# Attention row-max matmuls and reductions run seventeen rows ahead of the exponent rows instead of sixteen

A Trainium2 kernel in raw Bass, reviewed for correctness before it was run.

## The reference

~~~python
import numpy as np
import jax
import jax.numpy as jnp
def _softmax(x, axis=-1):
    return jax.nn.softmax(x, axis=axis)
def _gelu(x):
    return jax.nn.gelu(x, approximate=True)
def _silu(x):
    return jax.nn.silu(x)
def _sigmoid(x):
    return jax.nn.sigmoid(x)
def _layernorm(x, axis=-1, eps=1e-05):
    m = jnp.mean(x, axis=axis, keepdims=True)
    v = jnp.var(x, axis=axis, keepdims=True)
    return (x - m) / jnp.sqrt(v + eps)
def _scatter_add(tgt, idx, src, axis=0):
    return tgt.at[idx].add(src)
def _segment_sum(src, seg, n):
    return jax.ops.segment_sum(src, seg, n)
kernel_name = 'mk_seq_postln_d1_jaxref_r8_c66989'
def setup_inputs(seed: int=0):
    np.random.seed(seed)
    _w = jnp.asarray
    def _L0_attn_setup():
        import jax, jax.numpy as jnp
        import numpy as np
        D_MODEL = 128
        N_HEADS = 16
        D_HEAD = D_MODEL // N_HEADS
        M_SLOPE = 0.5
        BATCH = 2
        SEQ = 256
        def _alibi_bias(n_heads, seq_len, m, dtype):
            slopes = m ** jnp.arange(n_heads, dtype=dtype)
            pos = jnp.arange(seq_len, dtype=dtype)
            dist = jnp.abs(pos[:, None] - pos[None, :])
            return -dist[None, :, :] * slopes[:, None, None]
        key = jax.random.key(seed)
        k1, k2, k3 = jax.random.split(key, 3)
        x = jax.random.normal(k1, (BATCH, SEQ, D_MODEL), dtype=jnp.float32)
        qkv_w = jax.random.normal(k2, (3 * D_MODEL, D_MODEL), dtype=jnp.float32) * (1.0 / np.sqrt(D_MODEL))
        qkv_b = jnp.zeros((3 * D_MODEL,), dtype=jnp.float32)
        out_w = jax.random.normal(k3, (D_MODEL, D_MODEL), dtype=jnp.float32) * (1.0 / np.sqrt(D_MODEL))
        out_b = jnp.zeros((D_MODEL,), dtype=jnp.float32)
        return {'x': x, 'qkv_w': qkv_w, 'qkv_b': qkv_b, 'out_w': out_w, 'out_b': out_b}
    _L0_attn_in = _L0_attn_setup()
    def _L0_ffn_setup():
        import jax, jax.numpy as jnp
        import numpy as np
        S_LEN, BATCH, HIDDEN = (256, 2, 128)
        N_HEADS, N_KV = (16, 8)
        N_EXP, TOP_K, CAP_F = (8, 2, 1.25)
        FFN = 512
        HEAD_DIM = HIDDEN // N_HEADS
        Q_PER_KV = N_HEADS // N_KV
        EPS = 1e-05
        NEG = -1000000000.0
        def _ln(x, w, b):
            mu = jnp.mean(x, -1, keepdims=True)
            var = jnp.var(x, -1, keepdims=True)
            return (x - mu) * jax.lax.rsqrt(var + EPS) * w + b
        def _forward(hidden_states, ln1_weight, ln1_bias, ln2_weight, ln2_bias, qkv_weight, proj_weight, router_weight, moe_w1, moe_w2):
            S, B, H = hidden_states.shape
            ln1 = _ln(hidden_states, ln1_weight, ln1_bias)
            qkv = (ln1 @ qkv_weight.T).reshape(S, B, N_KV, (Q_PER_KV + 2) * HEAD_DIM)
            q_dim = Q_PER_KV * HEAD_DIM
            q = qkv[..., :q_dim].reshape(S, B, N_HEADS, HEAD_DIM)
            k = jnp.repeat(qkv[..., q_dim:q_dim + HEAD_DIM], Q_PER_KV, axis=2)
            v = jnp.repeat(qkv[..., q_dim + HEAD_DIM:], Q_PER_KV, axis=2)
            scores = jnp.einsum('sbhd,tbhd->bhst', q, k) / jnp.sqrt(jnp.float32(HEAD_DIM))
            causal = jnp.tril(jnp.ones((S, S), bool))
            attn = jax.nn.softmax(jnp.where(causal[None, None], scores, NEG), axis=-1)
            attn_out = jnp.einsum('bhst,tbhd->sbhd', attn, v).reshape(S, B, H)
            hidden_after_attn = hidden_states + attn_out @ proj_weight.T
            x = _ln(hidden_after_attn, ln2_weight, ln2_bias).reshape(-1, H)
            N = S * B
            probs = jax.nn.softmax(x.astype(jnp.float32) @ router_weight, axis=-1)
            top_p, top_i = jax.lax.top_k(probs, TOP_K)
            top_p = top_p / jnp.sum(top_p, -1, keepdims=True)
            flat_exp = top_i.reshape(-1)
            order = jnp.argsort(flat_exp)
            sorted_exp = flat_exp[order]
            counts = jnp.bincount(sorted_exp, length=N_EXP)
            offsets = jnp.concatenate([jnp.zeros((1,), counts.dtype), jnp.cumsum(counts)])
            within = jnp.arange(N * TOP_K) - offsets[sorted_exp]
            cap = int(np.ceil(N * TOP_K / N_EXP * CAP_F))
            keep = within < cap
            slot = jnp.where(keep, sorted_exp * cap + within, N_EXP * cap)
            tok_id = order // TOP_K
            padded_tokens = jnp.zeros((N_EXP * cap + 1, H), x.dtype).at[slot].set(x[tok_id])[:-1]
            padded_probs = jnp.zeros((N_EXP * cap + 1,), jnp.float32).at[slot].set(top_p.reshape(-1)[order])[:-1]
            padded_ids = jnp.zeros((N_EXP * cap + 1,), jnp.int32).at[slot].set(tok_id.astype(jnp.int32))[:-1]
            exp_in = padded_tokens.reshape(N_EXP, cap, H)
            act = jax.nn.gelu(jnp.einsum('ech,ehf->ecf', exp_in, moe_w1), approximate=False)
            exp_out = jnp.einsum('ecf,efh->ech', act, moe_w2).reshape(N_EXP * cap, H)
            weighted = exp_out * padded_probs[:, None].astype(exp_out.dtype)
            moe = jnp.zeros((N, H), exp_out.dtype).at[padded_ids].add(weighted)
            return hidden_after_attn + moe.reshape(S, B, H)
        ks = jax.random.split(jax.random.key(seed), 6)
        qkv_out = N_KV * (Q_PER_KV + 2) * HEAD_DIM
        sc = 0.02
        return {'hidden_states': jax.random.normal(ks[0], (S_LEN, BATCH, HIDDEN), jnp.float32), 'ln1_weight': jnp.ones((HIDDEN,), jnp.float32), 'ln1_bias': jnp.zeros((HIDDEN,), jnp.float32), 'ln2_weight': jnp.ones((HIDDEN,), jnp.float32), 'ln2_bias': jnp.zeros((HIDDEN,), jnp.float32), 'qkv_weight': jax.random.normal(ks[1], (qkv_out, HIDDEN), jnp.float32) * sc, 'proj_weight': jax.random.normal(ks[2], (HIDDEN, HIDDEN), jnp.float32) * sc, 'router_weight': jax.random.normal(ks[3], (HIDDEN, N_EXP), jnp.float32) * sc, 'moe_w1': jax.random.normal(ks[4], (N_EXP, HIDDEN, FFN), jnp.float32) * sc, 'moe_w2': jax.random.normal(ks[5], (N_EXP, FFN, HIDDEN), jnp.float32) * sc}
    _L0_ffn_in = _L0_ffn_setup()
    _d = {'L0_attn_x': _L0_attn_in['x'], 'L0_attn_qkv_w': _L0_attn_in['qkv_w'], 'L0_attn_qkv_b': _L0_attn_in['qkv_b'], 'L0_attn_out_w': _L0_attn_in['out_w'], 'L0_attn_out_b': _L0_attn_in['out_b'], 'L0_ffn_ln1_weight': _L0_ffn_in['ln1_weight'], 'L0_ffn_ln1_bias': _L0_ffn_in['ln1_bias'], 'L0_ffn_ln2_weight': _L0_ffn_in['ln2_weight'], 'L0_ffn_ln2_bias': _L0_ffn_in['ln2_bias'], 'L0_ffn_qkv_weight': _L0_ffn_in['qkv_weight'], 'L0_ffn_proj_weight': _L0_ffn_in['proj_weight'], 'L0_ffn_router_weight': _L0_ffn_in['router_weight'], 'L0_ffn_moe_w1': _L0_ffn_in['moe_w1'], 'L0_ffn_moe_w2': _L0_ffn_in['moe_w2']}
    _x0 = _d['L0_attn_x']
    _d['L0_attn_x'] = jax.random.normal(jax.random.fold_in(jax.random.key(seed), 1), (2, 1024, 128), dtype=_x0.dtype)
    del _x0
    return _d
def reference(L0_attn_x, L0_attn_qkv_w, L0_attn_qkv_b, L0_attn_out_w, L0_attn_out_b, L0_ffn_ln1_weight, L0_ffn_ln1_bias, L0_ffn_ln2_weight, L0_ffn_ln2_bias, L0_ffn_qkv_weight, L0_ffn_proj_weight, L0_ffn_router_weight, L0_ffn_moe_w1, L0_ffn_moe_w2):
    def _L0_attn_ref(x, qkv_w, qkv_b, out_w, out_b):
        import jax, jax.numpy as jnp
        import numpy as np
        D_MODEL = 128
        N_HEADS = 16
        D_HEAD = D_MODEL // N_HEADS
        M_SLOPE = 0.5
        BATCH = 2
        SEQ = 256
        def _alibi_bias(n_heads, seq_len, m, dtype):
            slopes = m ** jnp.arange(n_heads, dtype=dtype)
            pos = jnp.arange(seq_len, dtype=dtype)
            dist = jnp.abs(pos[:, None] - pos[None, :])
            return -dist[None, :, :] * slopes[:, None, None]
        batch, seq_len, d_model = x.shape
        qkv = x @ qkv_w.T + qkv_b
        qkv = qkv.reshape(batch, seq_len, N_HEADS, 3 * D_HEAD).transpose(0, 2, 1, 3)
        q, k, v = jnp.split(qkv, 3, axis=-1)
        scale = jnp.sqrt(jnp.asarray(D_HEAD, dtype=x.dtype))
        scores = jnp.einsum('bhid,bhjd->bhij', q, k) / scale
        scores = scores + _alibi_bias(N_HEADS, seq_len, M_SLOPE, x.dtype)[None]
        attn = jax.nn.softmax(scores, axis=-1)
        out = jnp.einsum('bhij,bhjd->bhid', attn, v)
        out = out.transpose(0, 2, 1, 3).reshape(batch, seq_len, d_model)
        return out @ out_w.T + out_b
    def _L0_ffn_ref(hidden_states, ln1_weight, ln1_bias, ln2_weight, ln2_bias, qkv_weight, proj_weight, router_weight, moe_w1, moe_w2):
        import jax, jax.numpy as jnp
        import numpy as np
        S_LEN, BATCH, HIDDEN = (256, 2, 128)
        N_HEADS, N_KV = (16, 8)
        N_EXP, TOP_K, CAP_F = (8, 2, 1.25)
        FFN = 512
        HEAD_DIM = HIDDEN // N_HEADS
        Q_PER_KV = N_HEADS // N_KV
        EPS = 1e-05
        NEG = -1000000000.0
        def _ln(x, w, b):
            mu = jnp.mean(x, -1, keepdims=True)
            var = jnp.var(x, -1, keepdims=True)
            return (x - mu) * jax.lax.rsqrt(var + EPS) * w + b
        def _forward(hidden_states, ln1_weight, ln1_bias, ln2_weight, ln2_bias, qkv_weight, proj_weight, router_weight, moe_w1, moe_w2):
            S, B, H = hidden_states.shape
            ln1 = _ln(hidden_states, ln1_weight, ln1_bias)
            qkv = (ln1 @ qkv_weight.T).reshape(S, B, N_KV, (Q_PER_KV + 2) * HEAD_DIM)
            q_dim = Q_PER_KV * HEAD_DIM
            q = qkv[..., :q_dim].reshape(S, B, N_HEADS, HEAD_DIM)
            k = jnp.repeat(qkv[..., q_dim:q_dim + HEAD_DIM], Q_PER_KV, axis=2)
            v = jnp.repeat(qkv[..., q_dim + HEAD_DIM:], Q_PER_KV, axis=2)
            scores = jnp.einsum('sbhd,tbhd->bhst', q, k) / jnp.sqrt(jnp.float32(HEAD_DIM))
            causal = jnp.tril(jnp.ones((S, S), bool))
            attn = jax.nn.softmax(jnp.where(causal[None, None], scores, NEG), axis=-1)
            attn_out = jnp.einsum('bhst,tbhd->sbhd', attn, v).reshape(S, B, H)
            hidden_after_attn = hidden_states + attn_out @ proj_weight.T
            x = _ln(hidden_after_attn, ln2_weight, ln2_bias).reshape(-1, H)
            N = S * B
            probs = jax.nn.softmax(x.astype(jnp.float32) @ router_weight, axis=-1)
            top_p, top_i = jax.lax.top_k(probs, TOP_K)
            top_p = top_p / jnp.sum(top_p, -1, keepdims=True)
            flat_exp = top_i.reshape(-1)
            order = jnp.argsort(flat_exp)
            sorted_exp = flat_exp[order]
            counts = jnp.bincount(sorted_exp, length=N_EXP)
            offsets = jnp.concatenate([jnp.zeros((1,), counts.dtype), jnp.cumsum(counts)])
            within = jnp.arange(N * TOP_K) - offsets[sorted_exp]
            cap = int(np.ceil(N * TOP_K / N_EXP * CAP_F))
            keep = within < cap
            slot = jnp.where(keep, sorted_exp * cap + within, N_EXP * cap)
            tok_id = order // TOP_K
            padded_tokens = jnp.zeros((N_EXP * cap + 1, H), x.dtype).at[slot].set(x[tok_id])[:-1]
            padded_probs = jnp.zeros((N_EXP * cap + 1,), jnp.float32).at[slot].set(top_p.reshape(-1)[order])[:-1]
            padded_ids = jnp.zeros((N_EXP * cap + 1,), jnp.int32).at[slot].set(tok_id.astype(jnp.int32))[:-1]
            exp_in = padded_tokens.reshape(N_EXP, cap, H)
            act = jax.nn.gelu(jnp.einsum('ech,ehf->ecf', exp_in, moe_w1), approximate=False)
            exp_out = jnp.einsum('ecf,efh->ech', act, moe_w2).reshape(N_EXP * cap, H)
            weighted = exp_out * padded_probs[:, None].astype(exp_out.dtype)
            moe = jnp.zeros((N, H), exp_out.dtype).at[padded_ids].add(weighted)
            return hidden_after_attn + moe.reshape(S, B, H)
        return _forward(hidden_states, ln1_weight, ln1_bias, ln2_weight, ln2_bias, qkv_weight, proj_weight, router_weight, moe_w1, moe_w2)
    x = L0_attn_x
    x = _layernorm(x + _L0_attn_ref(x, L0_attn_qkv_w, L0_attn_qkv_b, L0_attn_out_w, L0_attn_out_b), axis=-1)
    x = _layernorm(x + _L0_ffn_ref(x, L0_ffn_ln1_weight, L0_ffn_ln1_bias, L0_ffn_ln2_weight, L0_ffn_ln2_bias, L0_ffn_qkv_weight, L0_ffn_proj_weight, L0_ffn_router_weight, L0_ffn_moe_w1, L0_ffn_moe_w2), axis=-1)
    return x
_drawn_inputs = setup_inputs
def setup_inputs(seed=0):
    import zlib
    import numpy as np
    out = dict(_drawn_inputs(seed))
    spreads = {'L0_attn_qkv_b': (0.0, 0.1),
     'L0_attn_out_b': (0.0, 0.1),
     'L0_ffn_ln1_weight': (1.0, 0.6),
     'L0_ffn_ln1_bias': (0.0, 0.8),
     'L0_ffn_ln2_weight': (1.0, 0.6),
     'L0_ffn_ln2_bias': (0.0, 0.8)}
    factors = {'L0_ffn_router_weight': 3.366, 'L0_ffn_moe_w1': 2.905, 'L0_ffn_moe_w2': 2.873}
    for name, (base, spread) in spreads.items():
        noise = np.random.default_rng([zlib.crc32(name.encode()), seed]).standard_normal(out[name].shape)
        drawn = base * np.exp(spread * noise) if base else spread * noise
        out[name] = jnp.asarray(drawn.astype(out[name].dtype))
    for name, factor in factors.items():
        out[name] = (out[name] * factor).astype(out[name].dtype)
    return out
~~~

## The kernel before

This version passed the check below.

Parts that the change does not touch are left out, as marked.

~~~python
from contextlib import ExitStack
import concourse.bass as bass
from concourse import mybir
F32 = mybir.dt.float32
BF16 = mybir.dt.bfloat16
U32 = mybir.dt.uint32
ALU = mybir.AluOpType
ACT = mybir.ActivationFunctionType
AX = mybir.AxisListType
P = 128
S = 2
N = 1024
D = 128
H = 16
DH = D // H
NB = N // P
NT = S * NB
HALF = N // 2
QUARTER = N // 4
RING = 3
WIDE_RING = 7
TURN_COLS = 32
GROUP = 4
KEPT = 2 * GROUP
SCALE = float(DH) ** -0.5
PARTS = 3
PRODUCTS = PARTS * PARTS * DH
ROW_ALIBI = PRODUCTS
ROW_MAX = ROW_ALIBI + 3 * NB
K_MAX = ROW_MAX
K_EXP = ROW_MAX + PARTS
SLOTS = 4
SAVED = (48, 16, 16, 48)
FIRST = 3
PIECE_BANK = (6, 0, 1, 5, 1, 2, 7, 0)
V_BANK = (2, 7, 6, 0)
TURN_BANK = (4, 5, 3, 4)
W_BANK, LATE_BANK = 3, 1
TC = 4
CHUNKS = NT // TC
LAST = CHUNKS - 1
PER_S = CHUNKS // S
UNITS_C = H // 2
UNITS = CHUNKS * UNITS_C
PAIRS_C = UNITS_C // 2
PAIRS = CHUNKS * PAIRS_C
HALVES = 2 * UNITS
HALVES_C = 2 * UNITS_C
EXPERTS = 8
TOP = 2
CAP = 640
CT = CAP // P
F = 512
FT = F // P
KV = 8
QKV = 256
EPS = 1e-5
LAST_BANKS = (6, 7, 2, 3, 4)
XW = D + 2
TO = D
WEIGHT = D + 1
SMALL_DMAS = 9
WEIGHT_DMAS = 4
FILLS = EXPERTS + TOP * NT // 8
SCATTERS = 4
LAST_GROUPS = ((0, 2), (2, 4), (4, 8), (8, 12), (12, 14), (14, 16))
(RECIP_A, RECIP_B, TURN, PROJECT, HID, STATS0, ROOT0, X1, L1, T1, QKV_MM, SCORE, EXP2, MIX, ATT_T, PROJECT2, HID2,
 STATS2, ROOT2, X2, T2, LOGITS, LESS_MAX, EXP_LOGITS, ROUTE_A, ROUTE_B, RANK, SLOT, SCATTER0, SCATTER1, SCATTER2,
 SCATTER3) = range(32)
STAGES = SCATTER3 + 1
ENTRIES = {PROJECT: 1, T1: 1, QKV_MM: 2, ATT_T: 1, PROJECT2: 1, T2: 1, LOGITS: 1, RANK: 1}
AT = (
    {RECIP_A: 3, RECIP_B: 4, TURN: 5, PROJECT: 6, HID: 6, STATS0: 6, ROOT0: 7, X1: 7, L1: 9, T1: 10, QKV_MM: 11, SCORE: 11,
     EXP2: 11, MIX: 11, ATT_T: 11, PROJECT2: 12, HID2: 12, STATS2: 12, ROOT2: 13, X2: 13, T2: 15, LOGITS: 16,
     LESS_MAX: 16, EXP_LOGITS: 17, ROUTE_A: 17, ROUTE_B: 18, RANK: 19, SLOT: 19, SCATTER0: 20, SCATTER1: 21,
     SCATTER2: 22, SCATTER3: 23},
    {RECIP_A: 3, RECIP_B: 4, TURN: 5, PROJECT: 6, HID: 6, STATS0: 6, ROOT0: 7, X1: 7, L1: 9, T1: 10, QKV_MM: 11, SCORE: 11,
     EXP2: 12, MIX: 12, ATT_T: 13, PROJECT2: 14, HID2: 14, STATS2: 14, ROOT2: 15, X2: 15},
)
TAIL = ([(stage, LAST - 1) for stage in range(T2, ROUTE_B + 1)]
        + [(RECIP_A, LAST), (RECIP_B, LAST), (TURN, LAST), (RANK, LAST - 1), (SLOT, LAST - 1)]
# ... lines 82 to 89 left out
def ring_places():
    exps, late, n, wide = {}, {}, 0, 0
    for half in range(HALVES):
        if half == HALVES - 4:
            wide = n
        for stage, c in hooks(half):
            if stage in ENTRIES:
                late[stage, c] = n
                n += ENTRIES[stage]
        for j in range(GROUP * (half % 2), GROUP * (half % 2) + GROUP):
            for e in range(2):
                exps[half // 2, j, e] = n
# ... lines 102 to 107 left out
EXP_PLACE, LATE_PLACE, WIDE = ring_places()
# ... lines 109 to 113 left out
TABLES = 2
def loads_by(m):
    return sum(5 - 4 * (k == 0) + (k % UNITS_C < SLOTS) for k in range(m % SLOTS, m + 1, SLOTS))
def body(nc, t):
    with ExitStack() as ctx:
        def sb(name, shape, dt=F32):
            return ctx.enter_context(nc.sbuf_tensor(name, shape, dt))
        def sem(name):
            return ctx.enter_context(nc.semaphore(name))
        ps = ctx.enter_context(nc.psum_tensor("ps", [P, 8, 512], F32))
# ... lines 124 to 136 left out
        bias_qk, bias_q_scaled = sb("bias_qk", [P, 2]), sb("bias_q_scaled", [P, 1])
        parts = sb("parts", [P, 4, PARTS, 512], BF16)
        v_all = sb("v_all", [P, S * H, NB, DH])
        q_stacks = sb("q_stacks", [K_EXP, SLOTS, N], BF16)
        k_stacks = sb("k_stacks", [K_EXP, SLOTS, 2, N], BF16)
        slope_eye = sb("slope_eye", [P, H, P], BF16)
        v_unit = sb("v_unit", [P, SLOTS, NB, 2, 32])
        distance = sb("distance", [P, P], BF16)
        row_max, max_rest = sb("row_max", [P, 2, NB]), sb("max_rest", [P, 2, NB])
# ... lines 146 to 197 left out
        ld_columns, bq_ready, b_added = sem("ld_columns"), sem("bq_ready"), sem("b_added")
        qk_ready, qf_ready, q1_ready, r1_ready, q2_ready, q3_ready = (
            sem("qk_ready"), sem("qf_ready"), sem("q1_ready"), sem("r1_ready"), sem("q2_ready"), sem("q3_ready"))
        rest_left, rest_middle, rest_low = sem("rest_left"), sem("rest_middle"), sem("rest_low")
        rest_saved, first_loaded = sem("rest_saved"), sem("first_loaded")
        loaded_direct = sem("loaded_direct")
        parts_saved = [sem(f"parts_saved{b}") for b in range(4)]
        v_ready, v_kept, v_zeros, v_ones = sem("v_ready"), sem("v_kept"), sem("v_zeros"), sem("v_ones")
        loaded = [sem(f"loaded{k}") for k in range(SLOTS)]
        max_loaded = [sem(f"max_loaded{k}") for k in range(SLOTS)]
        max_saved = [sem(f"max_saved{b}") for b in range(2)]
        v_copied = sem("v_copied")
# ... lines 210 to 242 left out
        E_ = EXPERTS
# ... lines 244 to 252 left out
        def turn_of(m):
            return m // SLOTS + 1
        def piece(y):
            s, k = y // 4, y % 4
# ... lines 257 to 259 left out
        def first_copies(y, e):
            c, half = piece(y)[1:]
            rows = slice(DH * head_of(0, e), DH * head_of(0, e) + DH)
            for i in range(PARTS):
                to = slice(PARTS * DH * i, PARTS * DH * (i + 1))
                if c == 0:
                    yield (q_stacks[to, 0, HALF * e:HALF * (e + 1)],
                           parts[rows, y, i, :].unsqueeze(1).broadcast_to([DH, PARTS, HALF]))
                else:
                    yield k_stacks[to, 0, e, HALF * half:HALF * (half + 1)], parts[rows, y, :, :]
# ... lines 270 to 285 left out
        def _(sp):
# ... lines 287 to 297 left out
            def first_stack(y):
                sp.wait_ge(q3_ready, y + 1)
                for out, src in first_copies(y, 1):
                    sp.dma_start(out, src).then_inc(loaded_direct, 16)
            def load_tables(m):
                slot, half, h = m % SLOTS, (m // UNITS_C) % 2, head_of(m, 0)
                sp.dma_start(k_stacks[ROW_ALIBI:ROW_MAX, slot, :, :],
                             t["c_alibi_k"][h:h + 3:2].rearrange("e r n -> r e n")).then_inc(loaded[slot], 16)
                if m % UNITS_C < SLOTS:
                    sp.dma_start(q_stacks[ROW_ALIBI:ROW_MAX, slot, :].rearrange("r (e n) -> r e n", e=2),
                                 t["c_alibi_q"][:, HALF * half:HALF * (half + 1)].unsqueeze(1).broadcast_to(
                                     [ROW_MAX - ROW_ALIBI, 2, HALF])).then_inc(loaded[slot], 16)
            def load_parts(m):
                slot, s, half = m % SLOTS, m // (2 * UNITS_C), (m // UNITS_C) % 2
                for e in range(2):
                    h = head_of(m, e)
                    sp.dma_start(q_stacks[0:PRODUCTS, slot, HALF * e:HALF * (e + 1)],
                                 q_dram[s, h, :, :, HALF * half:HALF * (half + 1)].rearrange(
                                     "p d n -> (p d) n").unsqueeze(1).broadcast_to([PARTS * DH, PARTS, HALF])
                                 ).then_inc(loaded[slot], 16)
                    sp.dma_start(k_stacks[0:PRODUCTS, slot, e, :],
                                 k_dram[s, h].rearrange("d p n -> (d p) n").unsqueeze(0).broadcast_to(
                                     [PARTS, PARTS * DH, N])).then_inc(loaded[slot], 16)
            def load_max(m):
                b = m % 2
                sp.wait_ge(max_swapped, m + 1)
                sp.dma_start(max_dram[b], max_turned[:, b, :]).then_inc(max_saved[b], 16)
                sp.wait_ge(max_saved[b], 16 * (m // 2) + 16)
                sp.dma_start(q_stacks[ROW_MAX:K_EXP, m % SLOTS, :].rearrange("a (i b r) -> a i b r", i=NB, b=4),
                             max_dram[b].rearrange("(b a i) r -> a i b r", b=4, a=4)[0:PARTS]
                             ).then_inc(max_loaded[m % SLOTS], 16)
            def send_out(p):
                sp.wait_ge(o_kept, p + 1)
# ... lines 331 to 346 left out
            load_max(0)
            for m in range(UNITS):
                if m % UNITS_C == 1 and m > UNITS_C:
                    load_heads(m // UNITS_C - 1, 0, PAIRS_C)
                if m + 3 < UNITS:
                    if m > 0:
                        sp.wait_ge(ring_full, EXP_PLACE[m - 1, NB - 1, 1] + 1)
                    if m + 3 == UNITS_C:
                        sp.wait_ge(parts_saved[3], SAVED[3])
                    if m + 3 == PER_S * UNITS_C:
                        sp.wait_ge(rest_saved, 16 * sum(1 if piece(y)[1] else PARTS for y in range(4, 8)))
                    load_tables(m + 3)
                    load_parts(m + 3)
                if m + 1 < UNITS:
                    load_max(m + 1)
                if m % 2 == 0 and m >= 2:
# ... lines 363 to 395 left out
        def _(pool):
            pool.dma_start(distance[:], t["c_distance"]).then_inc(ld_const, 16)
            pool.dma_start(slope_eye[:, 0:4, :], t["c_slope_eye"][0:4].rearrange("h p n -> p h n")).then_inc(ld_const, 16)
            pool.dma_start(k_stacks[ROW_MAX:K_EXP, :, :, :].rearrange("r k e n -> r (k e) n"),
                           t["c_minus"].unsqueeze(1).broadcast_to([PARTS, 2 * SLOTS, N])).then_inc(ld_const, 16)
            pool.dma_start(wo_nat[:], t["out_w"]).then_inc(late_w, 16)
            pool.dma_start(wq_nat[:], t["qkv_w2"].rearrange("(a p) d -> p a d", p=P)).then_inc(late_w, 16)
# ... lines 403 to 406 left out
            pool.wait_ge(v_zeros, 3)
            for k in range(SLOTS):
                r = k % 2
                pool.memset(v_unit[:, k, :, :, 16 + DH * r:16 + DH * (r + 1)], 1.0).then_inc(v_ones, 1)
            pool.wait_ge(v_ones, SLOTS)
            pool.wait_ge(late_w, 48)
            pool.tensor_copy(wo_order[:].rearrange("p (g r e) -> p g r e", g=PAIRS_C, e=2),
# ... lines 414 to 418 left out
            def split_rest(y):
# ... lines 420 to 434 left out
                if c == 0:
                    for i in range(PARTS):
                        pool.dma_start(q_dram[s, :, i, :, cols], parts[:, b, i, :]).then_inc(saved, 16)
                else:
                    pool.dma_start(k_dram[s, :, :, :, cols].rearrange("h d p n -> (h d) p n"),
                                   parts[:, b, :, :]).then_inc(saved, 16)
            def copy_v(m):
                slot, r, first = m % SLOTS, m % 2, m // (2 * UNITS_C) * H + head_of(m, 0)
                pool.tensor_copy(v_unit[:, slot, :, :, DH * r:DH * (r + 1)],
                                 v_all[:, first:first + 3:2, :, :].rearrange("p e j d -> p j e d")).then_inc(v_copied, 1)
# ... lines 445 to 521 left out
            def late(stage, c):
# ... lines 523 to 562 left out
                if SCATTER0 <= stage <= SCATTER3:
# ... lines 564 to 569 left out
                    for i in range(first, first + TOP * TC // SCATTERS):
                        k, j = i // TC, i % TC
                        pool.indirect_dma_start(
                            out=xd, out_offset=bass.IndirectOffsetOnAxis(ap=slot_u[c][:, k, j:j + 1], axis=0),
                            in_=row_of[k][:, TC * c + j, :], in_offset=None, bounds_check=E_ * CAP - 1,
                            oob_is_err=False).then_inc(scattered, 16)
            pool.wait_ge(v_kept, 2)
            copy_v(0)
            copy_v(1)
# ... lines 579 to 583 left out
            split_max(1)
            for m in range(UNITS):
                for stage, c in hooks(2 * m):
                    late(stage, c)
                if m + 3 < UNITS:
                    if m > 0:
                        pool.wait_ge(pv_done, NB * m)
                    copy_v(m + 3)
                fetch(m)
                for stage, c in hooks(2 * m + 1):
                    late(stage, c)
                if m + 2 < UNITS:
                    split_max(m + 2)
            for stage, c in TAIL:
# ... lines 598 to 611 left out
        def _(pe):
# ... lines 613 to 644 left out
            project(3)
            pe.wait_ge(qf_ready, 2)
            pe.wait_ge(x_kept[2], 1)
            project_v(2)
            pe.wait_ge(x_kept[3], 1)
            project_v(3)
            def first_work(i):
                if i in (3, 5, 7, 9):
                    y = 4 + (i - 3) // 2
                    if y == 4:
                        pe.wait_ge(qf_ready, 3)
                    if y in (5, 6, 7):
                        pe.wait_ge(v_kept, (1, 2, 4)[y - 5])
                    project(y)
                if i == 11:
                    pe.wait_ge(late_w, 48)
                    pe.wait_ge(wo_ordered, 1)
                    pe.wait_ge(qf_ready, 5)
                    pe.transpose(ps[:, LATE_BANK, 0:P], wo_order[:], ident[:])
                    for a in range(2):
                        pe.transpose(ps[:, LATE_BANK, (1 + a) * P:(2 + a) * P], wq_nat[:, a, :], ident[:])
                    pe.transpose(ps[:, LATE_BANK, 3 * P:4 * P], wp_nat[:], ident[:]).then_inc(late_turned, 1)
            def scores(out, lhs, rhs, m, e, blk, on_diagonal):
# ... lines 668 to 671 left out
                return mm
            def max_half(m, i, h):
                k, slot, e = NB * m + i, m % SLOTS, i // 4
                if h == 0 and k >= 2:
                    pe.wait_ge(mx_used, k - 1)
# ... lines 677 to 680 left out
            def ring_bank(n):
                if RING <= n < WIDE:
                    pe.wait_ge(ring_read, n - RING + 1)
                elif n == WIDE:
                    pe.wait_ge(mx_used, NB * UNITS)
                elif n >= WIDE + WIDE_RING - RING:
                    pe.wait_ge(ring_read, max(WIDE, n - WIDE_RING + 1))
                return ps[:, ring_of(n), :]
            def exp_half(m, j, e):
                slot = m % SLOTS
                scores(ring_bank(EXP_PLACE[m, j, e]), k_stacks[0:K_EXP, slot, e, P * j:P * (j + 1)],
                       q_stacks[0:K_EXP, slot, HALF * e:HALF * (e + 1)], m, e, j,
                       (m // UNITS_C) % 2 == j // 4).then_inc(ring_full, 1)
            def values(m, group):
                for j in range(GROUP * group, GROUP * (group + 1)):
                    if j == 0:
                        pe.wait_ge(v_copied, m + 1)
# ... lines 698 to 700 left out
                    for c in range(4):
                        mm = pe.matmul(ps_o[32 * c:32 * c + 32, :], v_unit[:, m % SLOTS, j, c // 2, :],
                                       probs[:, (NB * m + j) % KEPT, QUARTER * c:QUARTER * (c + 1)],
                                       start=(m % 2 == 0 and j == 0), stop=(m % 2 == 1 and j == NB - 1),
# ... lines 705 to 712 left out
                    out = ring_bank(n)
                    for j in range(TC):
                        mm = pe.matmul(out[:, j * P:(j + 1) * P], turned[:, b, j * P:(j + 1) * P], wo_t[:],
                                       start=True, stop=True)
                if stage == T1:
                    pe.wait_ge(l1_ready, c + 1)
                    out = ring_bank(n)
                    for j in range(TC):
                        mm = pe.transpose(out[:, j * P:(j + 1) * P], l1[:, j, :], ident[:])
                if stage == QKV_MM:
                    pe.wait_ge(ring_read, LATE_PLACE[T1, c] + 1)
                    for j in range(TC):
                        if j % 2 == 0:
                            out = ring_bank(n + j // 2)
                        mm = pe.matmul(out[:, (j % 2) * QKV:(j % 2 + 1) * QKV], turned[:, b, j * P:(j + 1) * P],
                                       wq_t[:], start=True, stop=True)
                        if j == 1:
                            mm.then_inc(ring_full, 1)
                if stage == ATT_T:
                    if c < PER_S:
                        mm = pe.matmul(ring_bank(n), wv_t[:], turned[:, b, :], start=True, stop=True)
                    else:
                        pe.wait_ge(att_ready, c - PER_S + 1)
                        out = ring_bank(n)
                        for j in range(TC):
                            mm = pe.transpose(out[:, j * P:(j + 1) * P], l1[:, j, :], ident[:])
                if stage == PROJECT2:
                    pe.wait_ge(ring_read, LATE_PLACE[ATT_T, c] + 1)
                    out = ring_bank(n)
                    for j in range(TC):
                        mm = pe.matmul(out[:, j * P:(j + 1) * P], turned[:, b, j * P:(j + 1) * P], wp_t[:],
                                       start=True, stop=True)
                if stage == T2:
                    pe.wait_ge(x2_ready, c + 1)
                    out = ring_bank(n)
                    for j, a in enumerate(tiles(c)):
                        mm = pe.transpose(out[:, j * P:(j + 1) * P], row_of[0][:, a, 0:D], ident[:])
                if stage == LOGITS:
                    if c == 0:
                        pe.wait_ge(small_loaded, 16 * SMALL_DMAS)
                    pe.wait_ge(ring_read, LATE_PLACE[T2, c] + 1)
                    out = ring_bank(n)
                    for j in range(TC):
                        mm = pe.matmul(out[:, j * EXPERTS:(j + 1) * EXPERTS], turned[:, b, j * P:(j + 1) * P],
                                       router[:], start=True, stop=True)
                if stage == RANK:
                    pe.wait_ge(hot_ready, c + 1)
                    out = ring_bank(n)[:, 0:TC * EXPERTS]
                    pe.matmul(out, before[:], hot_any[:, chunk(c), :].rearrange("p a e -> p (a e)"),
                              start=True, stop=False)
                    for a in range(TC * c + TC - 1):
                        lo = max(a + 1 - TC * c, 0)
                        mm = pe.matmul(out[:, lo * EXPERTS:], ones[:],
                                       hot_any[:, a, :].unsqueeze(1).broadcast_to([P, TC - lo, EXPERTS]),
                                       start=False, stop=(a == TC * c + TC - 2))
                mm.then_inc(ring_full, 1)
            pe.wait_ge(ld_const, 16 * 3)
            pe.wait_ge(x_kept[3], 1)
            pe.wait_ge(first_loaded, 16 * 3 * PARTS)
            pe.wait_ge(loaded[0], 16 * TABLES)
            for m in range(2):
                if m == 1:
                    pe.wait_ge(loaded[1], 16 * loads_by(1))
                for i in range(NB):
                    if m == 0 and i == 1:
                        pe.wait_ge(qf_ready, 4)
                        pe.wait_ge(v_kept, 3)
                    if m == 0 and i == GROUP:
                        pe.wait_ge(loaded_direct, 16 * 3 * PARTS)
                    for h in range(2):
                        max_half(m, i, h)
                    first_work(NB * m + i)
            pe.wait_ge(ld_slopes, 16)
            pe.wait_ge(late_kept, 5)
            pe.wait_ge(qf_ready, 8)
            for m in range(UNITS):
                for group in range(2):
                    for stage, c in hooks(2 * m + group):
                        late(stage, c)
                    for j in range(GROUP * group, GROUP * (group + 1)):
                        if j == 0:
                            pe.wait_ge(max_loaded[m % SLOTS], 16 * turn_of(m))
                            if m + 2 < UNITS:
                                pe.wait_ge(loaded[(m + 2) % SLOTS], 16 * loads_by(m + 2))
                        if m + 2 < UNITS:
                            for h in range(2):
                                max_half(m + 2, j, h)
                        for e in range(2):
                            exp_half(m, j, e)
                    if group == 1:
                        values(m, 0)
                    elif m > 0:
                        values(m - 1, 1)
            values(UNITS - 1, 1)
            for stage, c in TAIL:
                late(stage, c)
            def turn_x(e, u):
                pe.wait_ge(x_loaded[u], (e // 2 + 1) * 16 if isinstance(e, int) else (e - u) * 8 + 16)
                if not (isinstance(e, int) and e < 1):
                    pe.wait_ge(e_kept, e)
                for a in range(CT):
                    mm = pe.transpose(ps[:, a // 4, (a % 4) * P:(a % 4 + 1) * P], x_in[u][:, a, 0:D], ident[:])
                mm.then_inc(e_turned, 1)
            def up(e, u):
                pe.wait_ge(e_kept, e + 1)
                if not (isinstance(e, int) and e < 2):
                    pe.wait_ge(w_loaded[u], e // 2 * 32 if isinstance(e, int) else (e - u) * 16)
                for f in range(FT):
                    if not (isinstance(e, int) and e == 0 and f < 2):
                        pe.wait_ge(h_kept, e * FT + (f - 1))
                    for h in range(2):
                        mm = pe.matmul(ps[:, 2 + 2 * (f % 2) + h, 0:CAP // 2], w1[u][:, f * P:(f + 1) * P],
                                       x_in_t[u][:, h * CAP // 2:(h + 1) * CAP // 2], start=True, stop=True)
                    mm.then_inc(h_full, 1)
            def down(e, u):
                if not (isinstance(e, int) and e < 1):
                    pe.wait_ge(y_kept, e)
                for f in range(FT):
                    pe.wait_ge(h_kept, e * FT + (f + 1))
                    for a in range(CT):
                        mm = pe.matmul(ps[:, 6 + a // 4, (a % 4) * P:(a % 4 + 1) * P],
                                       act_t[u][:, f, a * P:(a + 1) * P], w2[u][:, f, :],
                                       start=(f == 0 and a % 4 == 0), stop=(f == FT - 1 and a in (3, CT - 1)))
                mm.then_inc(y_full, 1)
            pe.wait_ge(expert_w_loaded, 16 * WEIGHT_DMAS)
            pe.wait_ge(slots_ready, CHUNKS)
            turn_x(0, 0)
            up(0, 0)
            def down_last(e, u):
                pe.wait_ge(h_kept, e * FT + FT)
                pe.wait_ge(y_kept, e)
                for a in range(CT):
                    for f in range(FT):
                        mm = pe.matmul(ps[:, LAST_BANKS[a], 0:P], act_t[u][:, f, a * P:(a + 1) * P], w2[u][:, f, :],
                                       start=(f == 0), stop=(f == FT - 1))
                    mm.then_inc(tile_full, 1)
            def body(e, u):
                if has(e, 1):
                    turn_x(e + 1, 1 - u)
                if isinstance(e, int) and e == E_ - 1:
                    down_last(e, u)
                    return
                down(e, u)
                if has(e, 1):
                    up(e + 1, 1 - u)
            each_expert(pe, body)
        @block.scalar
        def _(act):
# ... lines 861 to 864 left out
            def project(y):
# ... lines 866 to 870 left out
                act.activation(out, ps[:, PIECE_BANK[y], :], ACT.Identity,
                               bias=(bias_q_scaled[:, 0:1] if c == 0 else bias_qk[:, 1:2]),
                               scale=(SCALE if c == 0 else 1.0)).then_inc(qf_ready, 1)
                act.wait_ge(qf_ready, y + 1)
                if y >= 4:
                    act.wait_ge(parts_saved[y % 4], SAVED[y % 4])
# ... lines 877 to 904 left out
            project(3)
            act.wait_ge(loaded_direct, 16 * 3 * PARTS)
            act.wait_ge(first_loaded, 16 * 3 * PARTS)
            for y in range(4, 8):
                project(y)
# ... lines 910 to 929 left out
            def late(stage, c):
# ... lines 931 to 967 left out
                if stage == RANK:
                    act.copy(rank[:], bank[:, 0:TC * EXPERTS]).then_inc(ring_read, 1)
            for m in range(UNITS):
                for j in range(NB):
                    if j % GROUP == 0:
                        for stage, c in hooks(2 * m + j // GROUP):
                            late(stage, c)
                    for e in range(2):
                        exponent(m, j, e)
                    if j == GROUP and m % 2 == 0 and m >= 2:
                        keep_out(m // 2 - 1)
            keep_out(PAIRS - 1)
# ... lines 980 to 1013 left out
        def _(dve):
# ... lines 1015 to 1036 left out
            def keep_v(g):
                s, blk = g // 2, 4 * (g % 2)
                dve.wait_ge(v_ready, g + 1)
                for a in range(4):
                    last = dve.tensor_tensor(
                        v_all[:, s * H:(s + 1) * H, blk + a, :],
                        ps[:, V_BANK[g], a * P:(a + 1) * P].rearrange("p (h d) -> p h d", h=H),
                        bias_all[:, :, 2, :], ALU.add)
                last.then_inc(v_kept, 1)
            for y in range(FIRST):
                second_left(y)
# ... lines 1048 to 1051 left out
            for g in range(4):
                keep_v(g)
            def reduce_row(m, i):
                k = NB * m + i
                dve.wait_ge(mx_full, k + 1)
# ... lines 1057 to 1127 left out
                if stage == MIX and c >= PER_S:
                    dve.wait_ge(sc_exp, c - PER_S + 1)
                    done(dve.tensor_tensor(sc_sum[:], sc_e[:, :, 0, :], sc_e[:, :, 1, :], ALU.add))
                    done(dve.reciprocal(sc_sum[:], sc_sum[:]))
                    done(dve.tensor_tensor(sc_p[:], sc_e[:], sc_sum[:].unsqueeze(2).broadcast_to([P, TC, 2, H]), ALU.mult))
                    for pos in range(2):
                        for r in range(2):
                            p_ = sc_p[:, :, pos, :].rearrange("p b (g r) -> p b r g", g=KV)[:, :, r]
                            last = dve.tensor_tensor(query_head(mix, pos, r),
                                                     head_cols(TC * c - TC * PER_S * (1 - pos), 24),
                                                     p_.unsqueeze(3).broadcast_to([P, TC, KV, DH]), ALU.mult)
                    done(last)
                    dve.tensor_tensor(l1[:], mix[:, :, 0, :], mix[:, :, 1, :], ALU.add).then_inc(att_ready, 1)
                if stage == HID2 and c == LAST:
                    dve.wait_ge(ring_read, LATE_PLACE[PROJECT2, c] + 1)
                    dve.tensor_tensor(hid_rows, x_rows, moved[:, b, :], ALU.add).then_inc(hid2_ready, 1)
                if stage == STATS2:
                    dve.wait_ge(hid2_ready, c + 1)
                    norm_stats(1, hid[:, b], c)
                if stage == X2 and c == LAST:
                    dve.wait_ge(rstd_ready[2], c + 1)
                    for j, a in enumerate(tiles(c)):
                        last = dve.tensor_scalar(row_of[0][:, a, 0:D], hid[:, b, j, :], mv[1][:, a, 0:1],
                                                 rstd[2][:, a:a + 1], ALU.subtract, ALU.mult)
                    last.then_inc(x2_ready, 1)
                if stage == LESS_MAX:
                    dve.wait_ge(ring_read, LATE_PLACE[LOGITS, c] + 1)
                    done(dve.tensor_reduce(lmax[:], logit_in[:], AX.X, ALU.max))
                    dve.tensor_tensor(logit[:], logit_in[:], lmax[:].unsqueeze(2).broadcast_to([P, TC, EXPERTS]),
                                      ALU.subtract).then_inc(logit_less_max, 1)
                if stage == ROUTE_A:
                    if c == 0:
                        dve.wait_ge(small_loaded, 16 * SMALL_DMAS)
                    dve.wait_ge(exp_ready, c + 1)
                    done(dve.tensor_reduce(lsum[:], lexp[:], AX.X, ALU.add))
                    done(dve.reciprocal(lsum[:], lsum[:]))
                    done(dve.tensor_tensor(lprob[:], lexp[:], lsum[:].unsqueeze(2).broadcast_to([P, TC, EXPERTS]),
                                           ALU.mult))
                    top_one(0, lprob)
                    done(dve.scalar_tensor_tensor(out=rest2[:], in0=hot[0], scalar=-2.0, in1=lprob[:],
                                                  op0=ALU.mult, op1=ALU.add))
                if stage == ROUTE_B:
                    top_one(1, rest2)
                    dve.tensor_tensor(hot_any[:, chunk(c), :], hot[0], hot[1], ALU.add).then_inc(hot_ready, 1)
                    done(dve.tensor_tensor(top_sum[:], top[0][:], top[1][:], ALU.add))
                    done(dve.reciprocal(top_sum[:], top_sum[:]))
                    for k in range(TOP):
                        dve.tensor_tensor(row_of[k][:, chunk(c), WEIGHT], top[k][:], top_sum[:], ALU.mult)
                if stage == SLOT:
                    dve.wait_ge(ring_read, LATE_PLACE[RANK, c] + 1)
                    done(dve.tensor_tensor(slot_of[:], rank[:], expert_base[:], ALU.add))
                    done(dve.scalar_tensor_tensor(out=fits[:], in0=rank[:], scalar=float(CAP), in1=slot_of[:],
                                                  op0=ALU.is_lt, op1=ALU.mult))
                    done(dve.tensor_tensor(picked[:], hots[:], fits[:].unsqueeze(1).broadcast_to(
                        [P, TOP, TC * EXPERTS]), ALU.mult))
                    done(dve.tensor_reduce(slot_f[:], picked[:].rearrange("p k (a e) -> p (k a) e", e=EXPERTS),
                                           AX.X, ALU.add))
                    dve.tensor_scalar(slot_u[c][:].rearrange("p k a -> p (k a)"), slot_f[:], float(EXPERTS * CAP), None,
                                      ALU.add).then_inc(slots_ready, 1)
                    dve.wait_ge(slots_ready, c + 1)
            for m in range(-2, UNITS):
                for i in range(NB):
                    if m + 2 < UNITS:
                        reduce_row(m + 2, i)
                    if i == 2 and 0 <= m + 1 < UNITS:
                        swap_max(m + 1)
                    if i % GROUP == GROUP - 1 and m >= 0:
                        for stage, c in hooks(2 * m + i // GROUP):
                            late(stage, c)
            for stage, c in TAIL:
                late(stage, c)
            def keep_x(e, u):
                dve.wait_ge(e_turned, e + 1)
                if not (isinstance(e, int) and e < 2):
                    dve.wait_ge(h_full, e * FT - FT)
                    dve.wait_ge(y_kept, e - 1)
                dve.tensor_copy(columns[u][:], x_in[u][:, :, TO:XW])
                dve.tensor_scalar(x_in_t[u], ps[:, 0:2, :].rearrange("p a n -> p (a n)")[:, 0:CAP],
                                  ln[:, 2:3], ln[:, 3:4], ALU.mult, ALU.add).then_inc(e_kept, 1)
            def keep_y(e, u):
                dve.wait_ge(y_full, e + 1)
                if not (isinstance(e, int) and e < 2):
                    dve.wait_ge(y_sent[u], (e - u) * (16 * CT // 2))
                dve.wait_ge(e_kept, e + 1)
                dve.tensor_copy(y_to[u][:], columns[u][:, :, 0])
                for a in range(CT):
                    last = dve.tensor_scalar(y_out[u][:, a, :], ps[:, 6 + a // 4, (a % 4) * P:(a % 4 + 1) * P],
                                             columns[u][:, a, 1:2], None, ALU.mult)
                last.then_inc(y_kept, 1)
            keep_x(0, 0)
            keep_x(1, 1)
            keep_y(0, 0)
            keep_x(2, 0)
            keep_y(1, 1)
            keep_x(3, 1)
            with dve.Fori(0, (E_ - 4) // 2) as turn:
                for u in range(2):
                    keep_y(turn * 2 + (2 + u), u)
                    keep_x(turn * 2 + (4 + u), u)
            keep_y(E_ - 2, 0)
            e, u = E_ - 1, 1
            dve.wait_ge(y_sent[u], (e - u) * (16 * CT // 2))
            dve.wait_ge(e_kept, e + 1)
            dve.tensor_copy(y_to[u][:], columns[u][:, :, 0])
            for a in range(CT):
                dve.wait_ge(tile_full, a + 1)
                dve.tensor_scalar(y_out[u][:, a, :], ps[:, LAST_BANKS[a], 0:P], columns[u][:, a, 1:2], None,
                                  ALU.mult).then_inc(tile_kept, 1)
            dve.wait_ge(base_ready, CHUNKS)
            for g in range(len(LAST_GROUPS) + 1):
                if g < len(LAST_GROUPS):
                    lo, hi = LAST_GROUPS[g]
                    dve.wait_ge(fetched[g], 16)
                    for k in range(TOP):
                        dve.tensor_tensor(x_tok[:, lo:hi, :], x_tok[:, lo:hi, :], got[:, lo:hi, k * D:(k + 1) * D],
                                          ALU.add).then_inc(sums_ready, 1)
                        dve.wait_ge(sums_ready, TOP * g + k + 1)
                    for a in range(lo, hi):
                        last = dve.bn_stats(last_stats[:, a, :], x_tok[:, a, :])
                    done(last)
                    for a in range(lo, hi):
                        last = dve.bn_aggr(mv[2][:, a, :], last_stats[:, a, :])
                    last.then_inc(last_var, 1)
                if g > 0:
# ... lines 1252 to 1261 left out
def constants():
# ... lines 1263 to 1277 left out
    return {
        "c_ident": eye.astype(np.float32),
        "c_alibi_q": bf16_bits(alibi_q),
        "c_alibi_k": bf16_bits(alibi_k),
        "c_minus": bf16_bits(-np.ones((PARTS, N))),
        "c_slope_eye": bf16_bits(slope[:, None, None] * eye[None]),
        "c_distance": bf16_bits(distance),
        "c_before": bf16_bits(rows < cols),
        "c_experts": np.stack([np.tile(EXPERTS - experts_, TC),
                               np.tile(CAP * experts_ - EXPERTS * CAP, TC)]).astype(np.float32),
# ... lines 1288 to 1290 left out
def program(nc, t):
    t["q_dram"] = nc.dram_tensor("q_dram", [S, H, PARTS, DH, N], BF16).ap()
    t["k_dram"] = nc.dram_tensor("k_dram", [S, H, DH, PARTS, N], BF16).ap()
    t["out_dram"] = nc.dram_tensor("out_dram", [PAIRS, 2 * DH, 8, QUARTER], F32).ap()
    t["max_dram"] = nc.dram_tensor("max_dram", [2, P, TURN_COLS], BF16).ap()
    t["xd"] = nc.dram_tensor("xd", [EXPERTS * CAP, XW], F32).ap()
    t["yt"] = nc.dram_tensor("yt", [TOP * NT * P, D], F32).ap()
    body(nc, t)
NAMES = {
# ... lines 1300 to 1304 left out
def kernel(**inputs):
# ... lines 1306 to 1311 left out
    for short, value in {**named, **constants()}.items():
        a = _np.ascontiguousarray(value)
        arrays[f"in_{short}"] = a
        ap = nc.dram_tensor(f"in_{short}", a.shape, mybir.dt.from_np(a.dtype), kind="ExternalInput").ap()
        t[short] = ap.bitcast(BF16) if a.dtype == _np.uint16 else ap
    t["out"] = nc.dram_tensor("out_0", [S, N, D], F32, kind="ExternalOutput").ap()
# ... lines 1318 to 1320 left out
~~~

## The change

The row-max pass used to run exactly two units (sixteen rows) ahead of the exponent pass. The change names that distance `LEAD = 2 * NB + 1` and numbers the max rows by one running index, so PE issues one more row in its prologue and every later row one step earlier. The wait for a unit's stacks moves into `max_row`, which performs it at the first row of each unit after unit 0. DVE reduces one row before its loop and then follows the same shifted index.

~~~diff
--- before.py
+++ after.py
@@ -17,8 +17,9 @@
 NT = S * NB
 HALF = N // 2
 QUARTER = N // 4
 RING = 3
+LEAD = 2 * NB + 1
 WIDE_RING = 7
 TURN_COLS = 32
 GROUP = 4
 KEPT = 2 * GROUP
@@ -769,20 +770,22 @@
             pe.wait_ge(ld_const, 16 * 3)
             pe.wait_ge(x_kept[3], 1)
             pe.wait_ge(first_loaded, 16 * 3 * PARTS)
             pe.wait_ge(loaded[0], 16 * TABLES)
-            for m in range(2):
-                if m == 1:
-                    pe.wait_ge(loaded[1], 16 * loads_by(1))
-                for i in range(NB):
-                    if m == 0 and i == 1:
-                        pe.wait_ge(qf_ready, 4)
-                        pe.wait_ge(v_kept, 3)
-                    if m == 0 and i == GROUP:
-                        pe.wait_ge(loaded_direct, 16 * 3 * PARTS)
-                    for h in range(2):
-                        max_half(m, i, h)
-                    first_work(NB * m + i)
+            def max_row(k):
+                m, i = k // NB, k % NB
+                if m > 0 and i == 0:
+                    pe.wait_ge(loaded[m % SLOTS], 16 * loads_by(m))
+                for h in range(2):
+                    max_half(m, i, h)
+            for k in range(LEAD):
+                if k == 1:
+                    pe.wait_ge(qf_ready, 4)
+                    pe.wait_ge(v_kept, 3)
+                if k == GROUP:
+                    pe.wait_ge(loaded_direct, 16 * 3 * PARTS)
+                max_row(k)
+                first_work(k)
             pe.wait_ge(ld_slopes, 16)
             pe.wait_ge(late_kept, 5)
             pe.wait_ge(qf_ready, 8)
             for m in range(UNITS):
@@ -791,13 +794,10 @@
                         late(stage, c)
                     for j in range(GROUP * group, GROUP * (group + 1)):
                         if j == 0:
                             pe.wait_ge(max_loaded[m % SLOTS], 16 * turn_of(m))
-                            if m + 2 < UNITS:
-                                pe.wait_ge(loaded[(m + 2) % SLOTS], 16 * loads_by(m + 2))
-                        if m + 2 < UNITS:
-                            for h in range(2):
-                                max_half(m + 2, j, h)
+                        if NB * m + j + LEAD < NB * UNITS:
+                            max_row(NB * m + j + LEAD)
                         for e in range(2):
                             exp_half(m, j, e)
                     if group == 1:
                         values(m, 0)
@@ -1184,12 +1184,15 @@
                                            AX.X, ALU.add))
                     dve.tensor_scalar(slot_u[c][:].rearrange("p k a -> p (k a)"), slot_f[:], float(EXPERTS * CAP), None,
                                       ALU.add).then_inc(slots_ready, 1)
                     dve.wait_ge(slots_ready, c + 1)
+            for k in range(LEAD - 2 * NB):
+                reduce_row(k // NB, k % NB)
             for m in range(-2, UNITS):
                 for i in range(NB):
-                    if m + 2 < UNITS:
-                        reduce_row(m + 2, i)
+                    k = NB * m + i + LEAD
+                    if k < NB * UNITS:
+                        reduce_row(k // NB, k % NB)
                     if i == 2 and 0 <= m + 1 < UNITS:
                         swap_max(m + 1)
                     if i % GROUP == GROUP - 1 and m >= 0:
                         for stage, c in hooks(2 * m + i // GROUP):
~~~

## The check

The check is the build for the chip, then a run in the instruction-level simulator with its race detector on. The run must end, and the outputs must be finite and agree with the reference within bounds. The ways it can end:

A. it passes
B. a data race: two accesses to the same memory (SBUF, PSUM or DRAM) that nothing orders, a PSUM bank conflict among them
C. a semaphore race: a wait that different increments can meet, or an increment or clear that is not ordered with a wait and can change what the wait sees
D. deadlock or hang: instructions wait on each other for ever, whether the build finds the cycle, the simulator stops, or the run times out
E. NaN or inf turns up in an output or on the way
F. wrong values: finite, but they differ from the reference by more than the check allows
G. a read of memory that was never written or still holds another tile's data, or an access out of bounds
H. the build refuses the kernel: no space, an operand or instruction that the hardware rules do not allow, or a check of the builder such as low-precision accumulation
I. the chip stops the program with an error

## The review, before the run

**Row coverage.** PE issues rows 0..16 in the prologue, then row `NB * m + j + LEAD` at step (m, j). Step (0, 0) gives row 17, and the guard ends at row `NB * UNITS - 1`. DVE reduces row 0, then row 1 at (-2, 0) and row 16 at (-1, 7). From m = 0 both engines handle the same row at the same step. Each row is produced and reduced once, in order.

**PSUM for max rows.** `pe.wait_ge(mx_used, k - 1)` still means row k-2 has been reduced. Row 16 should reuse row 14's pair of banks and waits for 15 reductions. The last max row moves from step (UNITS-3, 7) to (UNITS-3, 6). The wide ring's `pe.wait_ge(mx_used, NB * UNITS)` therefore still covers it.

**`row_max` halves.** Row 0 of unit m+3 is now reduced at DVE step (m, 7), into half (m+1)%2. That half's reader is `split_max(m + 1)`. `swap_max(m + 1)` at (m, 2) consumes the split's result, so the split should be finished five steps earlier. The bodies are not shown, but one extra row leaves this order intact.

**Stack slots.** Unit m+3's first max row is now at PE step (m, 7), where `max_row` waits on `loaded[m % SLOTS]` for `loads_by`. SP issues that load after ring entry `EXP_PLACE[m - 1, NB - 1, 1]`, which PE finished in unit m-1. SP's earlier `send_out` and `load_heads` calls depend on older units. There is less slack but no cycle. For unit 2 in the prologue, the load needs only the first pieces saved, not later PE work. The cumulative counts are unchanged.

**`first_work(16)`.** It does nothing, because its cases are 3, 5, 7, 9 and 11.

**Slope tables: the place that deserves the least trust.** The prologue used to cover units 0 and 1 only. Heads are taken as h and h+2, and `wo_order` groups them "(g r e)". Units 0 and 1 therefore use heads 0, 2 and 1, 3.

Pool loads exactly those, `slope_eye[:, 0:4, :]`, under `ld_const`. PE's `pe.wait_ge(ld_const, 16 * 3)` counts distance, these four slopes and the minus rows. The other twelve heads must be what `ld_slopes` guards. PE waits for it at `pe.wait_ge(ld_slopes, 16)`, formerly just before the first row of unit 2.

Row 16 is unit 2, i = 0, e = 0, so head 4. In half 0, its h = 0 matmul contains the diagonal block. `scores` takes m, e, blk and `on_diagonal`, and there it should add `slope_eye[:, 4, :]` times `distance`. The new prologue issues this row through `max_row(16)` before PE reaches `pe.wait_ge(ld_slopes, 16)`.

The waits PE has passed by then are `ld_const`, `late_w`, `loaded`, `qf_ready`, `v_kept`, `mx_used` and similar. None is the completion of the transfer that writes heads 4 to 15. `late_w` at `first_work(11)` counts other transfers. The Trainium skill's page "DMA: Bandwidth & Descriptors" says transfers on one queue are not ordered by completion, and only the full semaphore increment shows that data has landed. The DMA write and the PE read of head 4 are therefore unordered.

In simulated time the transfer probably lands well before row 16, so values may be right. The race detector should still report the pair. If the transfer were late, the read would meet unwritten SBUF instead. Moving the `ld_slopes` wait ahead of row 16 would close it.

**Numerics.** The arithmetic of each row is unchanged.

A 0.09, B 0.80, C 0.02, D 0.03, E 0.01, F 0.01, G 0.03, H 0.005, I 0.005

Forecast: B

## The result

The version failed with a data race.

~~~text
RaceCondition: Single-core race (core 0)
READ(slope_eye) without proper synchronization with prior op WRITE(slope_eye) that updates ld_slopes to 16, but this READ only waited on ld_slopes >= 0. The prior op is SDMA packets on SWDGE queue 0 (qPoolDynamic) engines 0,1,2,3,4,5,6,7,8,9,10,11,12,13,14,15 (#18 on engine 0).
Prior Instruction I-571 :  PL DMACopy out=[dt.bfloat16@slope_eye_set+512:[[2048, 128], [128, 12], [1, 128]]] in=[dt.bfloat16@in_c_slope_eye_set+65536:[[128, 128], [16384, 12], [1, 128]]] queue=qPoolDynamic mode=Copy oob_is_err=True cce_op=AluOpType.bypass single_packet=False ant_dge_precooked=False  update:S[ld_slopes]+=16
Current Instruction I-1501 :  PE Matmult out=[dt.float32@ps_set+1536:[[4096, 128], [1, 128]]] in=[dt.bfloat16@distance_set:[[128, 128], [1, 128]], dt.bfloat16@slope_eye_set+512:[[2048, 128], [1, 128]]] start_tensor_calc=False stop_tensor_calc=True tile_size=(128, 128) tile_position=(0, 0) 
~~~

## The repair

A later version passed the same check. Against the failing version:

~~~diff
--- before.py
+++ after.py
@@ -775,23 +775,24 @@
                 m, i = k // NB, k % NB
                 if m > 0 and i == 0:
                     pe.wait_ge(loaded[m % SLOTS], 16 * loads_by(m))
                 for h in range(2):
                     max_half(m, i, h)
             for k in range(LEAD):
                 if k == 1:
                     pe.wait_ge(qf_ready, 4)
                     pe.wait_ge(v_kept, 3)
+                if k == 2 * NB:
+                    pe.wait_ge(ld_slopes, 16)
                 if k == GROUP:
                     pe.wait_ge(loaded_direct, 16 * 3 * PARTS)
                 max_row(k)
                 first_work(k)
-            pe.wait_ge(ld_slopes, 16)
             pe.wait_ge(late_kept, 5)
             pe.wait_ge(qf_ready, 8)
             for m in range(UNITS):
                 for group in range(2):
                     for stage, c in hooks(2 * m + group):
                         late(stage, c)
                     for j in range(GROUP * group, GROUP * (group + 1)):
                         if j == 0:
                             pe.wait_ge(max_loaded[m % SLOTS], 16 * turn_of(m))
~~~

## Which parts matter

Each of these was run through the same check:

- only the part of the repair at lines 784 to 784 (from `if k == GROUP:`) of the failing version: passed the check
- only the part of the repair at lines 788 to 788 (from `pe.wait_ge(ld_slopes, 16)`) of the failing version: failed with a data race, as before

## Why

The fault is a wait that kept its old place while the rows it protects moved in front of it. In the version before the change the PE prologue ran `for m in range(2)` over `NB` rows each, so it covered max rows 0 to 15, all of units 0 and 1. Then came `pe.wait_ge(ld_slopes, 16)`. The first row of unit 2 followed inside the main loop, behind that wait.

The change sets `LEAD = 2 * NB + 1`, which is 17, and runs `for k in range(LEAD)`. The last trip is k = 16. In `max_row`, `k // NB` gives m = 2 and `k % NB` gives i = 0. One row of unit 2 is now issued in the prologue, still ahead of `pe.wait_ge(ld_slopes, 16)`.

The message's numbers name the data. `slope_eye` is `[P, H, P]`, so a partition holds 2048 elements and a head takes 128. The prior write starts at `slope_eye_set+512` and covers 12 blocks of 128, which is heads 4 to 15. Its source offset 65536 is 4 × 16384, head 4 of the constant.

The read is a PE `Matmult` of `slope_eye_set+512` for 128 elements, which is head 4, against `distance_set`. It is the slope and distance term of the scores. Its output `ps_set+1536` is the first 128 columns of bank 3, since a bank holds 512 elements. That fits the diagonal block of row i = 0.

The trip can be counted out although `head_of` is left out. The message says the read only waited on `ld_slopes >= 0`, so it comes before the wait. Rows 0 to 15 also came before the wait in the earlier version, which passed. Only k = 16 is new there.

The only slopes PE had a guarantee for at that point are `slope_eye[:, 0:4, :]`, covered by `pe.wait_ge(ld_const, 16 * 3)`. The other waits passed by then do not stand for completion of the transfer that raises `ld_slopes`. The write of head 4 and its read therefore have no order.

The repair has two parts. The added lines `if k == 2 * NB:` and `pe.wait_ge(ld_slopes, 16)` put the wait in front of `max_row(16)`. By itself this part passed the check. It is a cure, because PE now waits for the full increment of the transfer that writes heads 4 to 15 before it reads any of them. Rows 0 to 15 are not held back by it.

The other part deletes the old `pe.wait_ge(ld_slopes, 16)` after the prologue. By itself it failed with a data race, as before, and it has nothing to do with the cure. Once the early wait stands, the old one is met when PE reaches it, so deleting it is tidying.

The rest of the change stays as it was in the repaired version: the shifted index on DVE, the `loaded` wait inside `max_row`, and the earlier use of stacks and banks. That version passed, so none of these needed repair for this check.

The evidence does not settle whether the transfer had already finished in simulated time when row 16 read it, so it does not show whether the values would have been right.

## On a chip

The missing order is real on a chip: the Trainium skill's page "DMA: Bandwidth & Descriptors" says that only the full completion increment shows that a transfer has landed, and nothing else holds PE back here. If the transfer were late, row 16 would take whatever lay in SBUF for head 4's slopes and could give a wrong row maximum; the ones columns in `v_unit` suggest that a modest error cancels in the softmax, while a huge or non-finite one would not. How likely the transfer is to be late was not run.

## The review in hindsight

The review was right in letter and place. The deciding step was to count the prologue's last trip, "Row 16 is unit 2, i = 0, e = 0, so head 4", and then to compare it with the position of `pe.wait_ge(ld_slopes, 16)` and with the four heads that `ld_const` covers. It also named the cure that the later version used.

Three links were inferred from printed lines because `head_of` and the second slope transfer are left out: that units 0 and 1 use heads 0 to 3, that row 16 uses head 4, and that `ld_slopes` guards the other twelve. The message confirms the last two, with its read at offset 512 and its write of 12 blocks from the same offset. There is no real flaw in the argument.

## What to carry to other kernels

When a software pipeline's lead grows, list every wait between the prologue and the steady loop, and ask which rows or units each one protects. A lead that is no longer a whole number of units pulls the first row of the next unit across all of those waits. Constants loaded in several transfers deserve a separate look: find which slice each semaphore stands for and the first index that leaves the early slice. Then check that a wait for the later slice's semaphore stands in front of that first trip; here, adding it there passed the check with the later wait left in place and also with it deleted.
